# A change to a kernel

A Trainium2 kernel in raw Bass. Each change is traced through the code before it is run; then its result is given, and at the end why.

## The inputs

From the reference program:

~~~python
kernel_name = 'mk_adj_preln_d4_adj_r2_af1c97'
~~~

The reference program's inputs, by name, type and shape:

~~~text
x: float32 [1354, 256]
adj: float32 [1354, 1354]
L0_gnn_weight: float32 [256, 256]
L0_gnn_learnable_diag_1: float32 [256]
L0_gnn_bias: float32 [256]
L1_gnn_W_sa: float32 [256, 256]
L1_gnn_a_sa: float32 [1, 512]
L1_gnn_W_gcnb: float32 [256, 256]
L1_gnn_b_gcnb: float32 [256]
L1_gnn_Wa: float32 [1, 512]
L1_gnn_ba: float32 [1]
L1_gnn_Wb: float32 [1, 512]
L1_gnn_bb: float32 [1]
L2_gnn_W_stack: float32 [2, 256, 512]
L3_gnn_W1: float32 [256, 64]
L3_gnn_W2: float32 [64, 64]
L3_gnn_W3: float32 [256, 64]
L3_gnn_U1: float32 [2, 256, 256]
L3_gnn_U2: float32 [2, 256, 256]
L3_gnn_U3: float32 [2, 256, 256]
L3_gnn_gamma: float32 [256]
L3_gnn_beta: float32 [256]
~~~

## The kernel

This version passes the check below. Parts that the changes do not touch are left out, as marked.

~~~python
from contextlib import ExitStack
import concourse.bass as bass
from concourse import mybir
F32 = mybir.dt.float32
F32R = mybir.dt.float32r
U32 = mybir.dt.uint32
ALU = mybir.AluOpType
ACT = mybir.ActivationFunctionType
AX = mybir.AxisListType
P = 128
N = 1354
NT = -(-N // P)
# ... lines 13 to 21 left out
PIECES = [(0, 4), (4, 8), (8, NT)]
# ... lines 23 to 28 left out
PJ = {name: NT * k for k, name in enumerate(["L0", "L1", "L2a", "L2b", "L3s", "L3q", "L3a"])}
GA = {name: NT * k for k, name in enumerate(["L0", "L1b", "L1a", "L2a", "L2b", "L3s", "L3t", "A0", "A1"])}
SCO = {name: NT * k for k, name in enumerate(["L2a", "L2b", "A0", "A1"])}
MSK = {name: NT * k for k, name in enumerate(["L1a", "L2a", "L2b"])}
KEEP = {name: NT * k for k, name in enumerate(["A0", "A1"])}
WPREP = {name: k + 1 for k, name in enumerate(["L0", "L1", "L1r", "L2a", "L2b", "L3s", "L3u", "L3q", "L3a"])}
NORM = {name: k + 1 for k, name in enumerate(["L0", "L1", "L2", "L3", "end"])}
def wait(eng, sem, value):
    if isinstance(value, int) and value <= 0:
        return
    eng.wait_ge(sem, value)
def pipeline(eng, *steps, peel=3, first=0, ring=2):
# ... lines 41 to 47 left out
    if peel < NT:
        assert (NT - peel) % ring == 0
        with eng.Fori(peel, NT - ring + 1, ring) as t:
# ... lines 51 to 59 left out
def each_tile(eng, step):
    with eng.Fori(0, NT, 1) as t:
        step(t)
def build(nc, x, adjT, w0, d0, b0, w_sa, a_sa, w_gc, b_gc, wa, ba, wb, bb, w_l2, w1, w2, w3, u1, u2, u3, gamma,
          beta, out):
    with ExitStack() as ctx:
        def sb(name, shape, dt=F32, at=ctx):
            return at.enter_context(nc.sbuf_tensor(name, shape, dt))
        def sem(name):
            return ctx.enter_context(nc.semaphore(name))
        X = sb("x_rows", [P, NT, D])
# ... lines 71 to 112 left out
            AT = sb("adj_t", [P, NT, NP], F32, scope)
            with ExitStack() as s1:
                F2H = sb("feat2_hi", [P, NT, D + 2], F32R, s1)
                F2L = sb("feat2_lo", [P, NT, D + 2], F32R, s1)
                SLB = sb("s_left", [P, NP], F32, s1)
                WrH = sb("w_left_hi", [P, KB, P], F32R, s1)
                WrL = sb("w_left_lo", [P, KB, P], F32R, s1)
                wlr = sb("w_left_right", [P, KB, 2], F32, s1)
                abc = sb("a_bcast", [P, 2 * D], F32, s1)
                bgc = sb("b_gcnb_bcast", [P, D], F32, s1)
                junk = sb("junk", [P, D], F32, s1)
                U1B = sb("u_rows_l1", [P, NT, D], F32, s1)
            with ExitStack() as s2:
                TH = sb("whs_t_hi", [P, 4, NP], F32R, s2)
                TL = sb("whs_t_lo", [P, 4, NP], F32R, s2)
                QH = sb("q_hi", [P, 2, KB, P], F32R, s2)
                QL = sb("q_lo", [P, 2, KB, P], F32R, s2)
                vrow = sb("vrow", [P, D], F32, s2)
            with ExitStack() as s3:
                G2H = sb("feat3_hi", [P, NT, D], F32R, s3)
                G2L = sb("feat3_lo", [P, NT, D], F32R, s3)
                UG = sb("u_rows_l3", [P, NT, D], F32, s3)
                VH = sb("v_hi", [P, KB, BANK], F32R, s3)
                VL = sb("v_lo", [P, KB, BANK], F32R, s3)
        with ExitStack() as scope:
            E = sb("e_rows", [P, NT, N], F32, scope)
            with ExitStack() as s4:
                TQH = sb("qk_t_hi", [P, 2, NP], F32R, s4)
                TQL = sb("qk_t_lo", [P, 2, NP], F32R, s4)
            with ExitStack() as s5:
                EQ = sb("is_tie", [P, NT, N], mybir.dt.uint8, s5)
            sb("qk_hold", [P, 4 * NP], F32, scope)
            AQH = sb("aq_hi", [P, 2, P], F32R, scope)
            AQL = sb("aq_lo", [P, 2, P], F32R, scope)
            VQH = sb("wqk_hi", [P, KB, D], F32R, scope)
            VQL = sb("wqk_lo", [P, KB, D], F32R, scope)
            UA = sb("u_rows_a", [P, NT, D], F32, scope)
            ET2 = sb("kept_tile", [P, NP], F32, scope)
            gam = sb("gamma_bcast", [P, D], F32, scope)
            bet = sb("beta_bcast", [P, D], F32, scope)
        kept_t = [TMP[:, :], ET2[:, :]]
        SC = ctx.enter_context(nc.psum_tensor("scores", [P, 3 * BANK], F32))
        TP = ctx.enter_context(nc.psum_tensor("turned_ps", [P, 3 * BANK], F32))
        OUT = [ctx.enter_context(nc.psum_tensor(f"out{b}", [P, BANK], F32)) for b in range(2)]
        pbank = [[SC[:, 0:BANK], SC[:, BANK:2 * BANK], SC[:, 2 * BANK:]],
                 [OUT[0][:, :], OUT[1][:, :], TP[:, 2 * BANK:]]]
        TPS = TP[:, 0:NP].rearrange("p (j i) -> p j i", j=NT)
        ld_x, ld_adj, ld_small, ld_l1, ld_w, ld_late, stored = (sem(n) for n in (
            "ld_x", "ld_adj", "ld_small", "ld_l1", "ld_w", "ld_late", "stored"))
        consts = sem("consts")
        raw_ready = sem("raw_ready")
        w_hi, w_lo = sem("w_hi"), sem("w_lo")
        w12_t, w12_c, w12_m, w12_d = (sem(n) for n in ("w12_t", "w12_c", "w12_m", "w12_d"))
        var_ready, std_ready, norm_ready = sem("var_ready"), sem("std_ready"), sem("norm_ready")
        h_rows = sem("h_made")
        staged = sem("rows_staged")
        turned = sem("rows_turned")
        turn_hi, turn_lo = sem("turn_hi"), sem("turn_lo")
        projected = sem("projected")
        proj_hi, proj_read = sem("proj_hi"), sem("proj_read")
        strip_hi, strip_lo = sem("strip_hi"), sem("strip_lo")
        gathered, gather_read = sem("gathered"), sem("gather_read")
        q_staged, scored, maxed, exped = (sem(n) for n in ("q_staged", "scored", "maxed", "exped"))
        strip_turned, masked, kept = sem("strip_turned"), sem("masked"), sem("kept")
        z_summed, scored_z, e_raw = sem("z_summed"), sem("lrelu_made"), sem("e_raw")
        gate_in, gate_out = sem("gate_in"), sem("gate_out")
        sig_out, x_l1 = sem("sig_out"), sem("x_l1")
        adj_plus = sem("adj_plus")
        cand_ready, act_step = sem("cand_ready"), sem("act_step")
        flag_ready, flag_sum = sem("flag_ready"), sem("flag_sum")
        general = {name: sem(f"general_{name}") for name in KEEP}
        tie_step = {name: sem(f"tie_step_{name}") for name in KEEP}
        second_look = {name: sem(f"second_look_{name}") for name in KEEP}
        raised = sem("raised")
        pads = sem("pads")
        col_sums = sem("col_sums")
        dve_done = sem("dve_done")
        fin, x_beta = sem("final_rows"), sem("x_plus_beta")
        dve_lead, dve_mid, dve_tail, dve_seq = (sem(n) for n in ("dve_lead", "dve_mid", "dve_tail", "dve_seq"))
        fin_a = sem("final_scaled")
        block = ctx.enter_context(nc.Block())
        def w_rows(w):
            return w.rearrange("(k p) n -> p k n", p=P)
        def jrows(tile):
            return tile[:, 0:NP].rearrange("p (j i) -> p j i", j=NT)
        def turned_bank(b):
            return TP[:, BANK * b:BANK * b + D].rearrange("p (k i) -> p k i", k=KB)
        def turned_width(t, r):
            if r % 2:
                return t * P - P, 2 * P
            if isinstance(t, int) and t == NT - 1:
                return t * P, P
            return None, 0
        def turned_products(t, r, banks):
            c, n = turned_width(t, r)
            return [(c, n, pbank[r // 2][1 + k][:, 0:2 * n].rearrange("p (k i) -> p k i", k=2),
                     slice(2 * k, 2 * k + 2)) for k in range(banks if n else 0)]
        def cols(t):
# ... lines 211 to 217 stand in the diff
            for t in range(NT):
                sp.dma_start(AT[:, t, :], adjT[t * P:(t + 1) * P, :]).then_inc(ld_adj, 16)
            sp.dma_start(abc[:, :], a_sa.broadcast_to([P, 2 * D])).then_inc(ld_l1, 16)
            sp.dma_start(bgc[:, :], b_gc.rearrange("(a n) -> a n", a=1).broadcast_to([P, D])).then_inc(ld_l1, 16)
            sp.dma_start(bab[:, 0:1], ba.rearrange("(a n) -> a n", a=1).broadcast_to([P, 1])).then_inc(ld_l1, 16)
            sp.dma_start(bab[:, 1:2], bb.rearrange("(a n) -> a n", a=1).broadcast_to([P, 1])).then_inc(ld_l1, 16)
            sp.wait_ge(turned, PJ["L0"] + NT)
            sp.dma_start(raw[:, :, 0:D], w_rows(w_gc)).then_inc(ld_w, 16)
            sp.dma_start(raw[:, :, D + 6:D + 6 + D], w_rows(w_sa)).then_inc(ld_w, 16)
            for c, (w, half) in enumerate([(wa, 0), (wb, 0), (wa, 1), (wb, 1)]):
                sp.dma_start(raw[:, :, D + c:D + c + 1],
                             w[0:1, half * D:(half + 1) * D].rearrange("a (k p) -> p k a", p=P),
                             allow_slow_non_contiguous=True).then_inc(ld_w, 16)
            sp.wait_ge(turned, PJ["L1"] + NT)
            sp.dma_start(raw[:, :, 0:64], w_rows(w1)).then_inc(ld_w, 16)
            sp.dma_start(raw[0:64, 0, 64:128], w2).then_inc(ld_w, 16)
            sp.wait_ge(w12_m, 1)
            sp.dma_start(raw[:, :, 0:2 * D], w_rows(w_l2[0])).then_inc(ld_w, 16)
            sp.wait_ge(strip_lo, GA["L2a"] + NT)
            sp.wait_ge(strip_hi, GA["L2a"] + NT)
            sp.dma_start(raw[:, :, 0:2 * D], w_rows(w_l2[1])).then_inc(ld_w, 16)
            sp.wait_ge(strip_lo, GA["L2b"] + NT)
            sp.wait_ge(strip_hi, GA["L2b"] + NT)
            sp.dma_start(raw[:, :, 0:D], w_rows(u1[0])).then_inc(ld_w, 16)
            sp.dma_start(raw[:, :, D:2 * D], w_rows(u2[0])).then_inc(ld_w, 16)
            sp.wait_ge(w_hi, WPREP["L3s"])
            sp.wait_ge(w_lo, WPREP["L3s"])
            sp.dma_start(raw[:, :, 0:D], w_rows(u1[1])).then_inc(ld_w, 16)
            sp.dma_start(raw[:, :, D:2 * D], w_rows(u2[1])).then_inc(ld_w, 16)
            sp.wait_ge(gathered, GA["L3t"] + NT)
            sp.dma_start(raw[:, :, 128:192], w_rows(w3)).then_inc(ld_w, 16)
            sp.dma_start(gam[:, :], gamma.rearrange("(a n) -> a n", a=1).broadcast_to([P, D])).then_inc(ld_late, 16)
            sp.dma_start(bet[:, :], beta.rearrange("(a n) -> a n", a=1).broadcast_to([P, D])).then_inc(ld_late, 16)
            sp.wait_ge(strip_turned, SCO["A0"] + NT)
            sp.dma_start(raw[:, :, 0:D], w_rows(u3[0])).then_inc(ld_w, 16)
            sp.dma_start(raw[:, :, D:2 * D], w_rows(u3[1])).then_inc(ld_w, 16)
            for k, (t0, t1) in enumerate(PIECES):
                sp.wait_ge(fin, k + 1)
                full = min(t1, N // P)
                sp.dma_start(out[t0 * P:full * P, :].rearrange("(t p) d -> p t d", p=P),
                             Y[:, t0:full, :]).then_inc(stored, 16)
            sp.dma_start(out[full * P:N, :], Y[0:N - full * P, full, :]).then_inc(stored, 16)
            sp.wait_ge(stored, 16 * (len(PIECES) + 1))
        LD = {}
        n = 0
        for name, count in (("L0", 1), ("L1", 6), ("L1r", 2), ("L2a", 1), ("L2b", 1), ("L3s", 2), ("L3u", 2),
# ... lines 264 to 267 left out
        def _(pool):
# ... lines 269 to 276 left out
            def lo_of_tmp(g0, src):
                def step(t, b):
                    wait(pool, strip_hi, g0 + t + 1)
                    wait(pool, gathered, g0 + t - 1)
                    pool.tensor_tensor(SL[:, b, :, :], jrows(src[t % 3 if len(src) == 3 else b]), SH[:, b, :, :].bitcast(F32),
# ... lines 282 to 315 left out
            for name, pj in (("A0", "L3q"), ("A1", "L3a")):
# ... lines 317 to 319 left out
                if name == "A0":
                    pool.wait_ge(ld_late, 32)
                    pool.tensor_tensor(X[:, :, :], X[:, :, :], bet[:, :].rearrange("p (a d) -> p a d", a=1).broadcast_to(
                        [P, NT, D]), ALU.add).then_inc(x_beta, 1)
        @block.scalar
        def _(act):
            def split_w(name, dst, src):
                act.wait_ge(raw_ready, WPREP[name])
                act.activation(dst, src, ACT.Copy).then_inc(w_hi, 1)
# ... lines 329 to 332 left out
            def stage_norm(p0):
                def step(t, r):
                    wait(act, turned, p0 + t - 3)
                    act.activation(rows_in[:, r:r + 1, :], X[:, bass.ds(t, 1), :], ACT.Relu,
                                   bias=nmr[:, bass.ds(t, 1)], scale=rstd[:, bass.ds(t, 1)]).then_inc(staged, 1)
                return step
            def stage_copy(p0, src):
                def step(t, r):
                    wait(act, turned, p0 + t - 3)
                    act.activation(rows_in[:, r:r + 1, :], src[:, bass.ds(t, 1), :], ACT.Copy).then_inc(staged, 1)
# ... lines 343 to 345 left out
                    wait(act, turned, p0 + t + 1)
                    wait(act, projected, p0 + t - 2 - r % 2)
                    act.activation(hT_H[:, :, r, :], turned_bank(r % 2), ACT.Copy).then_inc(turn_hi, 1)
                return step
            def evac(p0, *parts):
                def step(t, r):
                    wait(act, projected, p0 + t + 1)
                    ins = None
                    for part in parts:
                        done = part(t, r)
                        ins = ins if done is None else done
                    ins.then_inc(proj_hi, 1)
                return step
            def project_rows(p0, stage, *parts, peel=7, before=()):
                pipeline(act, (2, turn(p0)), (0, stage), *before, (4, evac(p0, *parts)), peel=peel, ring=RT)
            def turned_part(dst, banks):
                def part(t, r):
                    for c, n, src, which in turned_products(t, r, banks):
                        ins = act.activation(dst(c, n)[:, which, :], src, ACT.Copy)
                    return ins if turned_products(t, r, banks) else None
                return part
            def copy_part(dst, bank, c0, n, scale=None):
                def part(t, r):
                    b = r % 2
                    if scale is None:
                        return act.activation(dst(t), pbank[b][bank][:, c0:c0 + n], ACT.Copy)
                    return act.activation(dst(t), pbank[b][bank][:, c0:c0 + n], ACT.Copy,
                                          scale=scale[:, bass.ds(t, 1)])
                return part
            def hi_of_adj(g0):
                def step(t, b):
                    wait(act, gathered, g0 + t - 1)
                    act.activation(SH[:, b, :, :], AT[:, :, cols(t)], ACT.Copy).then_inc(strip_hi, 1)
                return step
            def hi_of_tmp(g0, m0, src):
                def step(t, b):
                    wait(act, masked, m0 + t + 1)
                    wait(act, gathered, g0 + t - 1)
                    act.activation(SH[:, b, :, :], jrows(src[t % 3 if len(src) == 3 else b]), ACT.Copy).then_inc(strip_hi, 1)
                return step
            def exp_l2(s0):
                def step(t, b):
                    wait(act, maxed, s0 + t + 1)
                    wait(act, strip_turned, s0 + t - 1)
                    act.activation(expt[b][:, 0:N], SC[:, 0:N], ACT.Exp, bias=nmax[:, bass.ds(t, 1)],
# ... lines 391 to 397 stand in the diff
            act.wait_ge(projected, PJ["L0"] + NT)
            act.wait_ge(ld_adj, 16 * NT)
            for t in range(2):
                hi_of_adj(GA["L0"])(t, t)
            split_w("L1", WH[:, :, 0:D + 6 + D], raw[:, :, 0:D + 6 + D])
            act.activation(WrH[:, :, :], wlr[:, :, 0:1].broadcast_to([P, KB, P]), ACT.Copy).then_inc(w_hi, 1)
            act.activation(F2H[:, :, D:D + 2], onezero[:, :, :], ACT.Copy)
            pipeline(act, (0, hi_of_adj(GA["L0"])), first=2)
            act.wait_ge(gathered, GA["L0"] + NT)
            root("L1")
            act.wait_ge(w_lo, WPREP["L1r"])
            project_rows(
                PJ["L1"], stage_norm(PJ["L1"]), copy_part(lambda t: FH[:, bass.ds(t, 1), 0:D + 2], 0, 0, D + 2),
                copy_part(lambda t: F2H[:, bass.ds(t, 1), 0:D], 1, 0, D),
                copy_part(lambda t: SLB[:, cols(t)], 2, 0, P))
            act.wait_ge(projected, PJ["L1"] + NT)
            pipeline(act, (0, hi_of_adj(GA["L1b"])))
            def exp_l1(t, b):
                wait(act, scored_z, t + 1)
                act.activation(l1_strip[t % 3], l1_strip[t % 3], ACT.Exp, scale=-1.0).then_inc(e_raw, 1)
            for t in range(2):
                exp_l1(t, t)
            split_w("L2a", WH[:, :, 0:2 * D], raw[:, :, 0:2 * D])
            act.wait_ge(gate_in, 1)
            act.activation(tab[:, :, :], tab[:, :, :], ACT.Sigmoid).then_inc(gate_out, 1)
            pipeline(act, (0, later(exp_l1, 2)), (1, hi_of_tmp(GA["L1a"], MSK["L1a"], l1_strip)), peel=NT)
            for t0, t1 in PIECES:
                act.wait_ge(gather_read, GA["L1a"] + t1)
                act.activation(U1B[:, t0:t1, :], U1B[:, t0:t1, :], ACT.Sigmoid).then_inc(sig_out, 1)
            root("L2")
            act.wait_ge(x_l1, 1)
            def norm_h(t, r=0):
                act.activation(H[:, bass.ds(t, 1), :], X[:, bass.ds(t, 1), :], ACT.Relu, bias=nmr[:, bass.ds(t, 1)],
                               scale=rstd[:, bass.ds(t, 1)]).then_inc(h_rows, 1)
            for name in ("L2a", "L2b"):
                if name == "L2b":
                    split_w("L2b", WH[:, :, 0:2 * D], raw[:, :, 0:2 * D])
                    act.wait_ge(gather_read, GA["L2a"] + NT)
                act.wait_ge(w_lo, WPREP[name])
                act.wait_ge(gathered, GA[name])
                project_rows(
                    PJ[name], stage_norm(PJ[name]) if name == "L2a" else stage_copy(PJ[name], H), copy_part(lambda t: FH[:, bass.ds(t, 1), 0:D], 0, 0, D),
                    turned_part(lambda c, n: TH[:, :, bass.ds(c, n)], 2),
                    before=[(1, norm_h)] if name == "L2a" else [])
# ... lines 442 to 473 left out
            def coarse(name):
                out2 = UA[:, :, :].rearrange("p t d -> p (t d)")
                before = COARSE_BITS["A0"] if name == "A1" else 0
                with act.Fori(0, COARSE_BITS[name], 1) as i:
# ... lines 478 to 513 left out
        def _(pe):
# ... lines 515 to 525 left out
            def rows_times(r, dst, wh, wl, c0, n):
                terms = [(hT_H, wh), (hT_L, wh), (hT_H, wl)]
                for m, (left, right) in enumerate(terms):
# ... lines 529 to 532 left out
            def rows_times_turned(r0, r1, dst, wh, wl, c0):
                terms = [(wh, hT_H), (wh, hT_L), (wl, hT_H)]
                for m, (left, right) in enumerate(terms):
# ... lines 536 to 557 left out
            def gather(g0, *groups):
                def step(t, b):
# ... lines 560 to 562 left out
                    for c0, fh, fl, n in groups:
                        for m, (left, right) in enumerate([(SH, fh), (SL, fh), (SH, fl)]):
# ... lines 565 to 569 left out
            def scores_l2(s0):
                def step(t, b):
                    wait(pe, q_staged, s0 + t + 1)
                    wait(pe, exped, s0 + t)
                    for c, n in CHUNKS:
                        for m, (q, k2) in enumerate([(QH, TH), (QL, TH), (QH, TL)]):
# ... lines 576 to 588 left out
            def scores_a(s0):
                def step(t, b):
                    wait(pe, q_staged, s0 + t + 1)
                    wait(pe, exped, s0 + t - 1)
                    for c, n in CHUNKS:
                        for m, (q, k2) in enumerate([(AQH, TQH), (AQL, TQH), (AQH, TQL)]):
# ... lines 595 to 609 left out
            pe.wait_ge(w_lo, WPREP["L0"])
            project_rows(PJ["L0"], lambda t, r: rows_times(r, pbank[r % 2][0], WH, WL, 0, 2 * D))
            pe.wait_ge(proj_read, PJ["L0"] + NT)
            pe.wait_ge(proj_hi, PJ["L0"] + NT)
            pipeline(pe, (0, gather(GA["L0"], one)))
            pe.wait_ge(w_lo, WPREP["L1r"])
            pe.wait_ge(gather_read, GA["L0"] + NT)
# ... lines 617 to 625 left out
            pe.wait_ge(ld_w, LD["L1r"])
# ... lines 627 to 636 left out
            def proj_l2(t, r):
                ins = rows_times(r, pbank[r % 2][0][:, 0:D], WH, WL, 0, D)
                both = turned_blocks(t, r, WH, WL, 4)
                return ins if both is None else both
# ... lines 641 to 655 left out
            def proj_l3s(t, r):
                rows_times(r, pbank[r % 2][0], WH, WL, 0, 2 * D)
                return rows_times(r, pbank[r % 2][1], VH, VL, 0, 2 * D)
            project_rows(PJ["L3s"], proj_l3s)
            pe.wait_ge(proj_read, PJ["L3s"] + NT)
            pe.wait_ge(proj_hi, PJ["L3s"] + NT)
            pipeline(pe, (0, gather(GA["L3t"], one, (D, G2H, G2L, D))))
            pe.wait_ge(w_lo, WPREP["L3q"])
            pe.wait_ge(gather_read, GA["L3t"] + NT)
            def proj_l3a(t, r):
                ins = rows_times(r, pbank[r % 2][0], WH, WL, 0, 2 * D)
                both = turned_blocks(t, r, VQH, VQL, 2)
                return ins if both is None else both
            def proj_l3q(t, r):
                both = turned_blocks(t, r, VQH, VQL, 2)
                return both if both is not None else pe.transpose(pbank[r // 2][1][:, 0:P], ident[:, :], ident[:, :])
            project_rows(PJ["L3q"], proj_l3q)
            for name, pj in (("A0", "L3q"), ("A1", "L3a")):
                pe.wait_ge(proj_read, PJ[pj] + NT)
                pe.wait_ge(proj_hi, PJ[pj] + NT)
                pipeline(pe, (0, scores_a(SCO[name])))
                for k, (c0, c1) in enumerate([(0, 1), (1, 3)]):
                    pe.wait_ge(flag_ready, 2 * (name == "A1") + k + 1)
                    pe.matmul(OUT[0][0:1, c0:c1], onezero[:, 0, 0:1], flags[:, c0:c1], start=True,
                              stop=True).then_inc(flag_sum, 1)
                pipeline(pe, (0, turn_a(SCO[name], KEEP[name], GA[name])), (1, gather(GA[name], one)))
                if name == "A0":
                    pe.wait_ge(w_lo, WPREP["L3a"])
                    pe.wait_ge(gather_read, GA["A0"] + NT)
                    project_rows(PJ["L3a"], proj_l3a)
        @block.vector
        def _(dve):
            seq = [0]
            def then(ins):
                seq[0] += 1
                ins.then_inc(dve_seq, 1)
                dve.wait_ge(dve_seq, seq[0])
            base = {}
            def chain(s, per_tile):
                b0_ = base.get(id(s), 0)
                base[id(s)] = b0_ + NT * per_tile
                def link(t, k, ins):
                    ins.then_inc(s, 1)
                    dve.wait_ge(s, t * per_tile + (b0_ + k))
# ... lines 700 to 710 stand in the diff
                dve.tensor_scalar(var[:, :], mv[:, :, 1], LN_EPS, None, ALU.add).then_inc(var_ready, 1)
                dve.wait_ge(std_ready, NORM[name])
                then(dve.reciprocal(rstd[:, :], std[:, :]))
                dve.scalar_tensor_tensor(out=nmr[:, :], in0=mv[:, :, 0], scalar=-1.0, in1=rstd[:, :], op0=ALU.mult,
                                         op1=ALU.mult).then_inc(norm_ready, 1)
            def split_w(name, dst, src, hi):
                dve.wait_ge(w_hi, WPREP[name])
                dve.tensor_tensor(dst, src, hi.bitcast(F32), ALU.subtract).then_inc(w_lo, 1)
            def turn(p0):
                def step(t, r):
                    wait(dve, turn_hi, p0 + t + 1)
                    wait(dve, projected, p0 + t - 2 - r % 2)
                    dve.tensor_tensor(hT_L[:, :, r, :], turned_bank(r % 2), hT_H[:, :, r, :].bitcast(F32),
                                      ALU.subtract).then_inc(turn_lo, 1)
                return step
            tick_at = [-1]
            def tick():
                tick_at[0] += 1
                return dve.memset(ticks[:, tick_at[0]:tick_at[0] + 1], 0.0)
            def mark(s):
                tick().then_inc(s, 1)
            def evac(p0, body):
                def step(t, r):
                    wait(dve, projected, p0 + t + 1)
                    wait(dve, proj_hi, p0 + t + 1)
                    body(t, r).then_inc(proj_read, 1)
                return step
            def project_rows(p0, body, peel=7):
                pipeline(dve, (2, turn(p0)), (4, evac(p0, body)), peel=peel, ring=RT)
            def lo_of_turned(t, r, dst_lo, dst_hi, banks):
                ins = None
                for c, n, src, which in turned_products(t, r, banks):
                    ins = lo(dst_lo[:, which, bass.ds(c, n)], src, dst_hi[:, which, bass.ds(c, n)])
                return ins
            def lo(dst, src, hi):
                return dve.tensor_tensor(dst, src, hi.bitcast(F32), ALU.subtract)
            def lo_of_adj(g0):
                def step(t, b):
                    wait(dve, strip_hi, g0 + t + 1)
                    wait(dve, gathered, g0 + t - 1)
                    lo(SL[:, b, :, :], AT[:, :, cols(t)], SH[:, b, :, :]).then_inc(strip_lo, 1)
                return step
            def read(g0, body):
                def step(t, b):
                    wait(dve, gathered, g0 + t + 1)
                    body(t, b).then_inc(gather_read, 1)
# ... lines 757 to 762 stand in the diff
            for k in range(KB):
# ... lines 764 to 771 stand in the diff
                lo(row(FL, t), pbank[b][0][:, D:2 * D], row(FH, t))
                link0(t, 1, dve.tensor_tensor(row(X, t), row(X, t), pbank[b][0][:, 0:D], ALU.add))
                return dve.tensor_tensor(row(X, t), row(X, t), bcast[:, :], ALU.add)
            project_rows(PJ["L0"], evac_l0)
            dve.wait_ge(proj_read, PJ["L0"] + NT)
            dve.wait_ge(ld_adj, 16 * NT)
            for t in range(2):
                lo_of_adj(GA["L0"])(t, t)
            dve.wait_ge(ld_w, LD["L1"])
            dve.wait_ge(ld_l1, 16 * 4)
            for k in range(KB):
                for side in range(2):
                    then(dve.tensor_tensor_reduce(out=junk[:, :], in0=raw[:, k, D + 6:D + 6 + D],
                                                  in1=abc[:, side * D:(side + 1) * D], scale=1.0, scalar=0.0,
                                                  op0=ALU.mult, op1=ALU.add, accum_out=wlr[:, k, side:side + 1]))
            dve.tensor_copy(raw[:, :, D + 4:D + 5], wlr[:, :, 1:2])
            dve.memset(raw[:, :, D + 5:D + 6], 0.0).then_inc(raw_ready, 2)
            split_w("L1", WL[:, :, 0:D + 6 + D], raw[:, :, 0:D + 6 + D], WH[:, :, 0:D + 6 + D])
            split_w("L1r", WrL[:, :, :], wlr[:, :, 0:1].broadcast_to([P, KB, P]), WrH[:, :, :])
            dve.tensor_scalar(F2L[:, :, D:D + 2], onezero[:, :, :], 0.0, None, ALU.mult)
            link_x0 = chain(dve_mid, 1)
            def read_l0(t, b):
                link_x0(t, 1, dve.tensor_tensor(row(X, t), row(X, t), OUT[b][:, 0:D], ALU.subtract))
                return stat(t, X)
            def sum_column(t, b):
                dve.tensor_reduce(one(colsum, t), AT[:, bass.ds(t, 1), :], AX.X, ALU.add).then_inc(col_sums, 1)
            pipeline(dve, (0, later(lo_of_adj(GA["L0"]), 2)), (1, read(GA["L0"], read_l0)), (0, sum_column))
            dve.wait_ge(gather_read, GA["L0"] + NT)
            norm_stats("L1")
            dve.wait_ge(col_sums, NT)
            then(dve.tensor_scalar(colsum, colsum, 1.0, 1e-12, ALU.add, ALU.max))
            then(dve.reciprocal(rcol, colsum))
            def evac_l1(t, r):
                b = r % 2
                lo(row(FL, t, D + 2), pbank[b][0][:, 0:D + 2], row(FH, t, D + 2))
                lo(row(F2L, t), pbank[b][1][:, 0:D], row(F2H, t))
                return dve.tensor_copy(vab[:, bass.ds(t, 1), :], pbank[b][0][:, D + 2:D + 5])
            project_rows(PJ["L1"], evac_l1)
            dve.wait_ge(w12_t, 1)
            dve.tensor_copy(raw[0:64, 1, 128:128 + D], TP[0:64, 0:D]).then_inc(w12_c, 1)
            dve.wait_ge(w12_m, 1)
            dve.tensor_copy(W12[:, :, :], TP[:, BANK:BANK + 128].rearrange("p (k n) -> p k n", k=KB)).then_inc(w12_d, 1)
            def z_l1(t, b):
                wait(dve, z_summed, t + 1)
                z = l1_strip[t % 3]
# ... lines 817 to 827 left out
            then(dve.tensor_tensor(tab[:, :, :], tab[:, :, :], vab[:, :, 0:2], ALU.add))
# ... lines 829 to 831 left out
            dve.wait_ge(ld_w, LD["L2a"])
# ... lines 833 to 849 left out
            def add_piece(k):
                t0, t1 = PIECES[k]
                dve.wait_ge(sig_out, k + 1)
                then(dve.tensor_tensor(X[:, t0:t1, :], X[:, t0:t1, :], U1B[:, t0:t1, :], ALU.add))
                for t in range(t0, t1):
                    stat(t, X)
# ... lines 856 to 863 left out
            norm_stats("L2")
# ... lines 865 to 868 left out
            for name in ("L2a", "L2b"):
                last = name == "L2b"
                if last:
                    dve.wait_ge(gather_read, GA["L2a"] + NT)
                    dve.wait_ge(ld_w, LD["L2b"])
                    mark(raw_ready)
                    split_w("L2b", WL[:, :, 0:2 * D], raw[:, :, 0:2 * D], WH[:, :, 0:2 * D])
                def evac_l2(t, r):
                    ins = lo(row(FL, t), pbank[r % 2][0][:, 0:D], row(FH, t))
                    both = lo_of_turned(t, r, TL, TH, 2)
                    return ins if both is None else both
                project_rows(PJ[name], evac_l2)
                def top(t, b):
                    wait(dve, scored, SCO[name] + t + 1)
                    dve.tensor_reduce(one(nmax, t), SC[:, 0:N], AX.X, ALU.max, negate=True).then_inc(maxed, 1)
# ... lines 884 to 889 left out
                def read_l2(t, b):
# ... lines 891 to 896 left out
                    if last:
                        link2(t, 3, ins)
                        link2(t, 4, dve.tensor_tensor(row(X, t), row(X, t), row(H, t), ALU.add))
                        ins = stat(t, X)
# ... lines 901 to 903 left out
            norm_stats("L3")
# ... lines 905 to 908 left out
            for t0, t1 in PIECES:
                dve.wait_ge(h_rows, NT + t1)
                then(dve.tensor_copy(FH[:, t0:t1, 0:D], H[:, t0:t1, :]))
                then(lo(FL[:, t0:t1, 0:D], H[:, t0:t1, :], FH[:, t0:t1, 0:D]))
            mark(adj_plus)
            dve.wait_ge(ld_w, LD["L3s"])
# ... lines 915 to 920 left out
            then(dve.tensor_scalar(rowsum, rowsum, 1e-12, None, ALU.max))
            dve.reciprocal(rrow, rowsum).then_inc(gate_in, 1)
            split_w("L3s", WL[:, :, 0:2 * D], raw[:, :, 0:2 * D], WH[:, :, 0:2 * D])
            dve.wait_ge(ld_w, LD["L3u"])
# ... lines 925 to 927 left out
            link_s = chain(dve_tail, 1)
            def evac_l3s(t, r):
                b = r % 2
                dve.scalar_tensor_tensor(out=row(FL, t), in0=pbank[b][1][:, 0:D], scalar=one(rrow, t),
                                         in1=row(FH, t).bitcast(F32), op0=ALU.mult, op1=ALU.subtract)
                dve.scalar_tensor_tensor(out=row(G2L, t), in0=pbank[b][1][:, D:2 * D], scalar=one(rcol, t),
                                         in1=row(G2H, t).bitcast(F32), op0=ALU.mult, op1=ALU.subtract)
                link_s(t, 1, dve.scalar_tensor_tensor(out=row(Y, t), in0=pbank[b][0][:, 0:D], scalar=one(rrow, t),
                                                      in1=row(H, t), op0=ALU.mult, op1=ALU.add))
                return dve.scalar_tensor_tensor(out=row(Y, t), in0=pbank[b][0][:, D:2 * D], scalar=one(rcol, t),
                                                in1=row(Y, t), op0=ALU.mult, op1=ALU.add)
            project_rows(PJ["L3s"], evac_l3s)
            dve.wait_ge(proj_read, PJ["L3s"] + NT)
            link_t3 = chain(dve_tail, 1)
            def read_l3t(t, b):
                link_t3(t, 1, dve.scalar_tensor_tensor(out=row(Y, t), in0=OUT[b][:, 0:D], scalar=one(rrow, t),
                                                       in1=row(Y, t), op0=ALU.mult, op1=ALU.add))
                return dve.scalar_tensor_tensor(out=row(Y, t), in0=OUT[b][:, D:2 * D], scalar=one(rcol, t),
                                                in1=row(Y, t), op0=ALU.mult, op1=ALU.add)
            pipeline(dve, (0, lo_of_adj(GA["L3t"])), (1, read(GA["L3t"], read_l3t)))
            dve.wait_ge(gather_read, GA["L3t"] + NT)
            dve.wait_ge(ld_w, LD["L3q"])
            dve.tensor_copy(raw[:, :, 0:64], W12[:, :, :])
            dve.memset(raw[:, :, 64:128], 0.0)
            dve.memset(raw[:, :, 192:256], 0.0).then_inc(raw_ready, 1)
            split_w("L3q", VQL[:, :, :], raw[:, :, 0:D], VQH[:, :, :])
            def evac_l3q(t, r):
                lo_of_turned(t, r, TQL, TQH, 1)
                return lo(row(FL, t), row(H, t), row(FH, t))
            project_rows(PJ["L3q"], evac_l3q)
            dve.wait_ge(consts, 5)
            for name in ("A0", "A1"):
                def top_a(t, b):
                    wait(dve, scored, SCO[name] + t + 1)
                    dve.tensor_reduce(one(nmax, t), [SC, TP][b][:, 0:N], AX.X, ALU.max, negate=True).then_inc(maxed, 1)
                pipeline(dve, (0, top_a))
                dve.wait_ge(exped, SCO[name] + NT)
                n = int(name == "A1")
                dve.tensor_scalar(target, zsum, P_NUC, None, ALU.mult)
                for kt in kept_t:
                    ins = dve.memset(kt[:, N:NP], 0.0)
                then(ins)
                def search(s, turns, base, own):
                    dve.memset(cut.bitcast(U32), BASE_BITS).then_inc(s, 1)
# ... lines 972 to 978 stand in the diff
                            done[0] += 1
                            return done[0]
                        def reached(k):
                            dve.wait_ge(s, i * steps + (base + 2 + k))
                        reached(counted(dve.tensor_tensor(cand.bitcast(U32), cut.bitcast(U32), bits.bitcast(U32),
                                                          ALU.bitwise_or)))
                        if own < NT:
                            dve.tensor_scalar(nudged, cand, -(1.0 - 2.0 ** -20), None,
                                              ALU.mult).then_inc(cand_ready, 1)
                        first = done[0]
                        for t in range(own):
                            if t >= 2:
                                reached(first + t - 1)
                            last = counted(dve.scalar_tensor_tensor(
                                out=kept_t[t % 2][:, 0:N], in0=E[:, t, :], scalar=cand[:, t:t + 1], in1=E[:, t, :],
                                op0=ALU.is_ge, op1=ALU.mult, accum_out=mass[:, t:t + 1]))
                        counted(dve.tensor_single_scalar(bits.bitcast(U32), bits.bitcast(U32), 1,
                                                         ALU.logical_shift_right))
                        if own < NT:
                            dve.wait_ge(act_step, i * (2 * ACT_TILES) + ((n * COARSE_BITS["A0"] + 1) * 2 * ACT_TILES))
                            reached(counted(dve.scalar_tensor_tensor(
                                out=acc[:, own:], in0=sign_sum[:, own:], scalar=float(N), in1=nudged[:, own:],
                                op0=ALU.add, op1=ALU.mult)))
                            last = counted(dve.scalar_tensor_tensor(
                                out=mass[:, own:], in0=acc[:, own:], scalar=-0.5, in1=relu_sum[:, own:],
                                op0=ALU.mult, op1=ALU.add))
                        reached(last)
                        reached(counted(dve.tensor_tensor(keep, mass, target, ALU.is_ge)))
# ... lines 1007 to 1012 stand in the diff
                                              (1 << (TOP_BIT + 1 - COARSE_BITS[name])) - 1, ALU.bitwise_or))
                then(dve.tensor_scalar(upper, upper, 1.0 + 2.0 ** -23, None, ALU.mult))
                t8, c8, x8 = (top8[:, k, :, :] for k in range(3))
                def wide(a, n):
                    return a.rearrange("p (t o) -> p t o", o=1).broadcast_to([P, NT, n])
                def look_below(s, base):
                    def below_upper(t):
                        if t >= 2:
                            dve.wait_ge(s, base + 2 * t - 1)
                        dve.scalar_tensor_tensor(out=kept_t[t % 2][:, 0:N], in0=E[:, t, :], scalar=upper[:, t:t + 1],
                                                 in1=E[:, t, :], op0=ALU.is_lt, op1=ALU.mult,
                                                 accum_out=below[:, t:t + 1]).then_inc(s, 1)
                    below_upper(0)
                    for t in range(NT):
                        if t + 1 < NT:
                            below_upper(t + 1)
                        dve.wait_ge(s, base + max(2 * t, 1))
                        dve.max(t8[:, t, :], kept_t[t % 2][:, 0:N]).then_inc(s, 1)
                    done = [base + 2 * NT]
                    dve.wait_ge(s, done[0])
                    def next_step(ins):
                        done[0] += 1
                        ins.then_inc(s, 1)
                        dve.wait_ge(s, done[0])
                    next_step(dve.tensor_tensor(above, zsum, below, ALU.subtract))
                    next_step(dve.tensor_tensor(c8[:, :, 0], above, t8[:, :, 0], ALU.add))
                    for k in range(1, 8):
                        next_step(dve.tensor_tensor(c8[:, :, k], c8[:, :, k - 1], t8[:, :, k], ALU.add))
                    next_step(dve.tensor_tensor(x8[:, :, 1:8], c8[:, :, 0:7], wide(target, 7), ALU.is_lt))
                    next_step(dve.tensor_tensor(x8[:, :, 0], above, target, ALU.is_lt))
                    next_step(dve.tensor_tensor(x8, x8, t8, ALU.mult))
                    next_step(dve.tensor_tensor(short, c8[:, :, 7], target, ALU.is_lt))
                    next_step(dve.tensor_tensor(over, above, target, ALU.is_ge))
                    return done[0]
                def above_eighth(s, base):
                    dve.tensor_tensor(c8, t8, wide(t8[:, :, 7], 8), ALU.is_gt).then_inc(s, 1)
                    dve.wait_ge(s, base + 1)
                    dve.tensor_tensor(c8, c8, t8, ALU.mult).then_inc(s, 1)
                    dve.wait_ge(s, base + 2)
                    dve.tensor_reduce(acc, c8, AX.X, ALU.add).then_inc(s, 1)
                    dve.wait_ge(s, base + 3)
                    dve.tensor_tensor(above, above, acc, ALU.add).then_inc(s, 1)
                    dve.wait_ge(s, base + 4)
                    return base + 4
                def raise_flags(k, *rows):
                    for c, flag in enumerate(rows, k):
                        then(dve.tensor_tensor(flag[:, NT - 1:], flag[:, NT - 1:], real[:, :], ALU.mult))
                        then(dve.tensor_reduce(flags[:, c:c + 1], flag, AX.X, ALU.max))
# ... lines 1061 to 1063 left out
                    then(dve.tensor_copy(flag_i[:, k:k + m], OUT[0][0:1, k:k + m]))
                    return [dve.value_load(flag_i[0:1, c:c + 1], min_val=0, max_val=P) for c in range(k, k + m)]
                then(dve.memset(tied, 0.0))
                then(dve.memset(bad, 0.0))
                seq[0] = look_below(dve_seq, seq[0])
                then(dve.tensor_tensor(open_, short, over, ALU.max))
                (unsettled,) = raise_flags(0, open_)
                with dve.If(unsettled >= 1):
# ... lines 1072 to 1083 left out
                    for k, ins in enumerate([
# ... lines 1085 to 1100 left out
                    for k, (dst, left, right, op) in enumerate([
# ... lines 1102 to 1141 left out
                then(tick())
# ... lines 1143 to 1157 left out
                def read_a(t, b):
# ... lines 1159 to 1164 left out
                    return stat(t, Y)
# ... lines 1166 to 1168 left out
                if name == "A0":
                    dve.wait_ge(ld_w, LD["L3a"])
# ... lines 1171 to 1178 left out
            norm_stats("end")
            dve.wait_ge(ld_late, 32)
            dve.wait_ge(x_beta, 1)
            for t0, t1 in PIECES:
                dve.wait_ge(fin_a, t1)
                then(dve.tensor_tensor(Y[:, t0:t1, :], Y[:, t0:t1, :],
                                       gam[:, :].rearrange("p (a d) -> p a d", a=1).broadcast_to([P, t1 - t0, D]),
                                       ALU.mult))
                dve.tensor_tensor(Y[:, t0:t1, :], Y[:, t0:t1, :], X[:, t0:t1, :], ALU.add).then_inc(fin, 1)
# ... lines 1188 to 1211 left out
~~~

## The check

Each version is built for the chip and then run in the instruction-level simulator with its race detector on. The run must end, and the outputs must be finite and agree with the reference within bounds. A version can fail by a data race, a semaphore race, a deadlock, NaN or inf, wrong values, a read of memory that it has not written, or a refusal by the build. The simulator fills memory that was never written with NaN and refuses most reads of bytes that still belong to an earlier tile. The race detector takes semaphore waits and drains, with what follows from them, as order. Queue order serves between TensorE's matmuls and transposes, except in the row-tile case below; on another engine it does not order a compute instruction's write after an earlier compute instruction's read, whatever the distance. It also counts as data races, when nothing orders them, two engines on one PSUM bank and 32-partition quadrant, reads included; two matmuls from different row tiles of one tiling mode into one bank and quadrant; and two Pool instructions in which different Q7 cores both read or both write the same 16 partitions, the cores being counted from each operand's start partition. A wait on an engine's compute instruction covers its earlier compute instructions. Most reads of SBUF or PSUM bytes last written under another tensor's name are refused, padding included.

## Change 1, to the kernel above

~~~diff
--- before.py
+++ after.py
@@ -211,7 +211,8 @@
             return bass.ds(t * P, P)
         @block.sync
         def _(sp):
-            sp.dma_start(X[:, :, :], x.rearrange("(t p) d -> p t d", p=P)).then_inc(ld_x, 16)
+            for t0, t1 in PIECES:
+                sp.dma_start(X[:, t0:t1, :], x[t0 * P:t1 * P, :].rearrange("(t p) d -> p t d", p=P)).then_inc(ld_x, 16)
             sp.dma_start(d1[:, :], d0.rearrange("(k p) -> p k", p=P), allow_slow_non_contiguous=True).then_inc(ld_small, 16)
             sp.dma_start(bcast[:, :], b0.rearrange("(a n) -> a n", a=1).broadcast_to([P, D])).then_inc(ld_small, 16)
             sp.dma_start(raw[:, :, 0:D], w_rows(w0)).then_inc(ld_w, 16)
@@ -391,7 +392,7 @@
                                    accum_out=zsum[:, bass.ds(t, 1)]).then_inc(exped, 1)
                 return step
             split_w("L0", WH[:, :, 0:2 * D], raw[:, :, 0:2 * D])
-            act.wait_ge(ld_x, 16)
+            act.wait_ge(ld_x, 16 * len(PIECES))
             root("L0")
             act.wait_ge(w_lo, WPREP["L0"])
             project_rows(PJ["L0"], stage_norm(PJ["L0"]), copy_part(lambda t: FH[:, bass.ds(t, 1), 0:D], 0, D, D))
@@ -700,11 +701,7 @@
                 return link
             def stat(t, src):
                 return dve.bn_stats(stats[:, bass.ds(t, 1), :], src[:, bass.ds(t, 1), :])
-            def norm_stats(name, src=None):
-                if src is not None:
-                    for t in range(NT):
-                        ins = stat(t, src)
-                    then(ins)
+            def norm_stats(name):
                 for t in range(NT):
                     ins = dve.bn_aggr(mv[:, t, :], stats[:, t, :])
                 then(ins)
@@ -757,6 +754,11 @@
                 return step
             one = lambda a, t: a[:, bass.ds(t, 1)]
             row = lambda a, t, n=D: a[:, bass.ds(t, 1), 0:n]
+            for k, (t0, t1) in enumerate(PIECES):
+                dve.wait_ge(ld_x, 16 * (k + 1))
+                for t in range(t0, t1):
+                    ins = stat(t, X)
+            then(ins)
             dve.wait_ge(ld_small, 16 * 2)
             then(dve.tensor_scalar(d1[:, :], d1[:, :], 1.0, None, ALU.add))
             dve.wait_ge(ld_w, LD["L0"])
@@ -764,8 +766,7 @@
                 ins = dve.tensor_scalar(raw[:, k, D:2 * D], raw[:, k, 0:D], d1[:, k:k + 1], None, ALU.mult)
             ins.then_inc(raw_ready, 1)
             split_w("L0", WL[:, :, 0:2 * D], raw[:, :, 0:2 * D], WH[:, :, 0:2 * D])
-            dve.wait_ge(ld_x, 16)
-            norm_stats("L0", X)
+            norm_stats("L0")
             link0 = chain(dve_tail, 1)
             def evac_l0(t, r):
                 b = r % 2
@@ -972,7 +973,7 @@
                     dve.memset(bits.bitcast(U32), 1 << TOP_BIT).then_inc(s, 1)
                     dve.wait_ge(s, base + 2)
                     steps = own + (7 if own < NT else 5)
-                    with dve.Fori(0, turns, 1) as i:
+                    def search_turn(i):
                         done = [0]
                         def counted(ins):
                             ins.then_inc(s, 1)
@@ -1007,6 +1008,11 @@
                         reached(counted(dve.tensor_tensor(cand, cand, keep, ALU.mult)))
                         reached(counted(dve.tensor_tensor(cut, cut, cand, ALU.max)))
                         assert done[0] == steps
+                    with dve.Fori(0, turns - turns % 2, 2) as i:
+                        search_turn(i)
+                        search_turn(i + 1)
+                    if turns % 2:
+                        search_turn(turns - 1)
                     return 2 + steps * turns
                 seq[0] += search(dve_seq, COARSE_BITS[name], seq[0], DVE_TILES)
                 then(dve.tensor_single_scalar(upper.bitcast(U32), cut.bitcast(U32),
~~~

### Trace

1. The diff in order.
 - Sync: one DMA of `X` becomes three, over `PIECES` = (0,4), (4,8), (8,11). Each does `then_inc(ld_x, 16)`.
 - Scalar: the wait on `ld_x` goes from 16 to 16*3 = 48.
 - Vector: `norm_stats` loses its `src` branch, which held the `stat` loop and its `then`.
 - Vector: a new block before the `ld_small` wait runs `stat(t, X)` per piece after `dve.wait_ge(ld_x, 16 * (k + 1))`, and one `then(ins)`.
 - Vector: `dve.wait_ge(ld_x, 16)` goes, and `norm_stats("L0", X)` becomes `norm_stats("L0")`.
 - Vector: `search` runs its turn as the function `search_turn(i)`, two per trip of a `Fori` of step 2, with a remainder call.

2. Bounds of the new DMAs. N = 1354 and NT = 11, so the last piece reads `x[1024:1408]`. Does `x` have 1408 rows? The old line `x.rearrange("(t p) d -> p t d", p=P)` filled `X[:, :, :]` of shape [128, 11, D]. That needs exactly 11*128 = 1408 rows, so the slice is inside. Destination shapes are [128,4,D], [128,4,D] and [128,3,D], which match 512, 512 and 384 source rows. Every byte of `X` is still written once, and the three pieces are disjoint.

3. Values of `ld_x`. The sync engine issues the three DMAs back to back, with no wait between them, then the small loads. All three can be in flight together, and the semaphore ends at 48. The scalar wait is for 48, the total, so at that point all three have landed.

4. The Vector waits.
 - k = 0: `wait_ge(ld_x, 16)`, then `stat(0..3, X)` reads tiles 0 to 3, which DMA 0 writes.
 - k = 1: wait for 32, then tiles 4 to 7.
 - k = 2: wait for 48, then tiles 8 to 10.
 
 Can 16 be reached without DMA 0 being complete? The Trainium skill's page on DMA states that a DMA runs on up to 16 engines that finish independently, each posting +1. It also states that two DMAs in flight on one semaphore can let a wait for 16·(k+1) pass before DMA k has landed, because the later DMA's early completions fill the count. Here the outermost dim is 128 partitions on both sides, so k is 16 engines per DMA. One possible mix is 15 increments from DMA 0 and 1 from DMA 1: the semaphore reads 16 while the partitions of one engine in tiles 0 to 3 are unwritten.

5. Does anything else order them? Same-queue issue might be offered as the order. The same page says that completion is not FIFO per issuing engine and that nothing orders DMAs across the 16 engines. Between the three `dma_start` lines there is no `sp.wait_ge`, so nothing closes the suspicion at k = 0. The same holds at 32 for k = 1, where DMA 2's increments can stand in for those of DMA 0 or 1. Only the wait for 48 is determined.

6. How does this compare with the kernel's other shared DMA semaphores? `ld_adj` is waited at 16*NT, its total. `ld_l1` is waited at 16*4, its four DMAs. `ld_small` is waited at 16*2, with two DMAs in view. `stored` is waited at 16*4, the total. `ld_w` is waited at intermediate counts, but the visible groups are separated: after `w0` stands `sp.wait_ge(turned, PJ["L0"] + NT)`, after the L1 group `turned` at `PJ["L1"] + NT`, after the two L1r loads `w12_m`, and after `u1[0]`/`u2[0]` waits on `w_hi` and `w_lo`. Each partial count there is met only by DMAs already issued. `ld_x` is the one without that separation.

7. Which kind of failure? The wait at 16 can be met by different sets of increments, from unordered DMAs on one semaphore: this is a semaphore race by the definition given. Its consequence is an unordered DVE read of `X` tiles against the DMA write, a data race on the same lines. The faulty wait comes before the read.

8. The statistics block otherwise. `stats` gets tiles 0 to 10 and `then(ins)` waits on the last `bn_stats`; a wait on an instruction covers its earlier ones, so the `bn_aggr` reads in `norm_stats("L0")` are ordered. `seq` counts in Python order, so moving one `then` earlier shifts no later value wrongly. `stat`, `one` and `row` exist before use. Later DVE writes of `X` in `evac_l0` come after the DVE wait for 48, so the removed `ld_x` wait leaves no hole there.

9. Other callers of `norm_stats` with a source? The printed ones, "L1", "L2", "L3" and "end", pass only a name. Good.

10. The search. Does unrolling by two break the counts? `reached(k)` waits for `i * steps + (base + 2 + k)`, and `done` is reset per call. First trip: i = 0, counts 1 to `steps`; then i + 1 = 1 starts at `steps`. The last call uses the integer `turns - 1`, giving (turns-1)*steps. The returned `2 + steps * turns` agrees. `act_step` has a per-turn term `i * (2 * ACT_TILES)`, also evaluated per turn, and the scalar side's loop is unchanged in number of turns. `last` and `first` are local to `search_turn` and set before use, as `own` > 0 for the main caller. Each turn still ends with the same instructions, and the next begins with the same waited OR, so adjacent turns keep the order of the old loop. The value of `COARSE_BITS` is not printed, so an empty `Fori` cannot be ruled out, and nothing printed points to one.

11. Deadlock? The sync engine issues the `X` loads first, with no wait before them, and `ld_x` reaches 48. Vector and scalar then go on. Nothing blocks.

12. Weighing. The one fault found is the partial-count wait on `ld_x` with three DMAs outstanding. It stands in the program on every schedule and comes at the start of the Vector stream. The forecast is that the check reports a semaphore race there; the dependent data race on `X` is the alternative label. If the detector took the DMAs of one queue as finishing in order, the remaining changes would hold.

Verdict before the run: it fails with a semaphore race (chance of passing: 8 in 100).

### Result

The version failed with a semaphore race.

~~~text
SemaphoreRace: DVE (I-6145) waits for semaphore $100 ld_x >= 16, which can be met by SP (I-52) (incremented it to 16) and also by SP (I-54) (incremented it to 48): on hardware the wait may pass after either.
~~~

## Trying a fix

Steps 4 and 5 found it: I-6145 is the k = 0 wait for 16, I-52 the first `X` load, I-54 the third, bringing `ld_x` to 48. Each piece needs its own semaphore; the wait for 32 has the same slip. This keeps the piecewise overlap.

~~~diff
--- before.py
+++ after.py
@@ -158,6 +158,7 @@
                  [OUT[0][:, :], OUT[1][:, :], TP[:, 2 * BANK:]]]
         TPS = TP[:, 0:NP].rearrange("p (j i) -> p j i", j=NT)
-        ld_x, ld_adj, ld_small, ld_l1, ld_w, ld_late, stored = (sem(n) for n in (
-            "ld_x", "ld_adj", "ld_small", "ld_l1", "ld_w", "ld_late", "stored"))
+        ld_x = [sem(f"ld_x{k}") for k in range(len(PIECES))]
+        ld_adj, ld_small, ld_l1, ld_w, ld_late, stored = (sem(n) for n in (
+            "ld_adj", "ld_small", "ld_l1", "ld_w", "ld_late", "stored"))
         consts = sem("consts")
         raw_ready = sem("raw_ready")
@@ -212,6 +213,6 @@
         @block.sync
         def _(sp):
-            for t0, t1 in PIECES:
-                sp.dma_start(X[:, t0:t1, :], x[t0 * P:t1 * P, :].rearrange("(t p) d -> p t d", p=P)).then_inc(ld_x, 16)
+            for k, (t0, t1) in enumerate(PIECES):
+                sp.dma_start(X[:, t0:t1, :], x[t0 * P:t1 * P, :].rearrange("(t p) d -> p t d", p=P)).then_inc(ld_x[k], 16)
             sp.dma_start(d1[:, :], d0.rearrange("(k p) -> p k", p=P), allow_slow_non_contiguous=True).then_inc(ld_small, 16)
             sp.dma_start(bcast[:, :], b0.rearrange("(a n) -> a n", a=1).broadcast_to([P, D])).then_inc(ld_small, 16)
@@ -393,5 +394,6 @@
                 return step
             split_w("L0", WH[:, :, 0:2 * D], raw[:, :, 0:2 * D])
-            act.wait_ge(ld_x, 16 * len(PIECES))
+            for piece_loaded in ld_x:
+                act.wait_ge(piece_loaded, 16)
             root("L0")
             act.wait_ge(w_lo, WPREP["L0"])
@@ -756,5 +758,5 @@
             row = lambda a, t, n=D: a[:, bass.ds(t, 1), 0:n]
             for k, (t0, t1) in enumerate(PIECES):
-                dve.wait_ge(ld_x, 16 * (k + 1))
+                dve.wait_ge(ld_x[k], 16)
                 for t in range(t0, t1):
                     ins = stat(t, X)
~~~

Each semaphore now receives one increment of 16 from one DMA, so every wait for 16 names one load, and the Scalar engine still waits for all three. Two more semaphores should fit in the 256 on the core, of which some are reserved. A left-out use of `ld_x` would break the build, which is unlikely since the change had to adjust its waits. The doubled search turn could hide a second fault, but its counts agree with the old loop. Chance of passing: 88 in 100.

The patched version passed the check.

The pass confirms that one semaphore per piece removes the race at both partial counts, and the build bears out the forecast's guess that no left-out line uses `ld_x` in a way that the list breaks. It is a cure: no order is added among the three loads, which stay in flight together, and the piecewise statistics stay. It costs two semaphores. The hunks were tested only together, and the patched version was not run on a chip.

## Why change 1 failed

The deciding rule is on the Trainium skill's DMA page: the increments of two DMAs in flight on one semaphore can fill each other's count, and DMA completion is not FIFO per issuing engine. Before the change one DMA filled all of `X`, and both engines waited for its full 16.

A chip could be harmed: the same page reports stale partitions from this pattern in one test program on trn2. This kernel on a chip: not run.

The trace in hindsight. Step 4 decided it, with 15 increments of one load and 1 of another making 16; step 5 found no `sp.wait_ge` between the loads, and step 7 named the failure. Step 7 appeals to a definition of a semaphore race that the check does not give. Step 6 rests partly on left-out lines: the increments of `turned` and `w12_m`, which are said to separate the `ld_w` groups, are not printed. Step 10 left the value of `COARSE_BITS` open. The patched version keeps the two-turn search and passed, so that doubt did not become a failure in the simulator.

To carry over. When one DMA is split into several that share a semaphore, check every wait below the full total: it tells which DMAs have landed only if every increment it does not count is ordered after that wait, or after the increments that it counts. A wait of the issuer between the DMAs helps only if it gives that order.
